# A change to a kernel

A Trainium2 kernel in raw Bass. Each change is traced through the code before it is run; then its result is given, and at the end why.

## The inputs

From the reference program:

~~~python
kernel_name = 'mk_hybrid_d1_jaxref_r8_58bbe9'
~~~

The reference program's inputs, by name, type and shape:

~~~text
L0_attn_a_x: float32 [16, 256, 128]
L0_attn_a_wq: float32 [16, 64, 128]
L0_attn_a_wk: float32 [16, 64, 128]
L0_attn_a_wv: float32 [16, 64, 128]
L0_attn_a_wo: float32 [128, 1024]
L0_attn_b_Wq: float32 [128, 128]
L0_attn_b_Wk: float32 [128, 128]
L0_attn_b_Wv: float32 [128, 128]
L0_attn_b_Wo: float32 [128, 128]
L0_attn_b_bo: float32 [128]
L0_ffn_slot_init: float32 [64, 128]
L0_ffn_w1: float32 [256, 64]
L0_ffn_b1: float32 [64]
L0_ffn_w2: float32 [64, 64]
L0_ffn_b2: float32 [64]
L0_ffn_tau: float32 [1]
L0_ffn_Wih: float32 [384, 128]
L0_ffn_Whh: float32 [384, 128]
L0_ffn_bih: float32 [384]
L0_ffn_bhh: float32 [384]
L0_ffn_wq: float32 [128, 32]
L0_ffn_bq: float32 [32]
L0_ffn_wk: float32 [128, 32]
L0_ffn_bk: float32 [32]
L0_ffn_wv: float32 [128, 128]
L0_ffn_bv: float32 [128]
L0_ffn_ln_g: float32 [128]
L0_ffn_ln_b: float32 [128]
L0_ffn_wvp: float32 [128, 128]
L0_ffn_bvp: float32 [128]
L0_ffn_wo: float32 [128, 128]
L0_ffn_bo: float32 [128]
~~~

## The kernel

This version passes the check below. Parts that the changes do not touch are left out, as marked.

~~~python
import concourse.bass as bass
from concourse import mybir
from contextlib import ExitStack
import numpy as np
F32 = mybir.dt.float32
F16 = mybir.dt.float16
BF16 = mybir.dt.bfloat16
ACT = mybir.ActivationFunctionType
ALU = mybir.AluOpType
X_AXIS = mybir.AxisListType.X
NB, SEQ, D = 16, 256, 128
NT = NB * SEQ // 128
QT = SEQ // 128
H = 16
EA = 64
EB = D // H
GA = H // 4
NS, TOPK, DQ, DH = 64, 8, D // 4, D // 2
EPS = 1e-5
V_UP = 32.0
CHUNKS = 2
CB = NB // CHUNKS
CT = CB * QT
PAIRS = CB // 2
MASKED = -1e30
LARGEST = 3e38
TAKEN = -3e38
W = EA + 1
ROLLS = H // 2
HV = 10
TB = 8
class Chain:
    def __init__(self, eng, sem):
        self.eng, self.sem, self.count, self.looped = eng, sem, 0, 0
    def link(self, ins):
        self.count += 1
        ins.then_inc(self.sem, 1)
        self.eng.wait_ge(self.sem, self.looped + self.count)
    def enter(self, trip, per):
        self.looped, self.before, self.per = trip * per, self.count, per
    def leave(self, trips):
        assert self.count - self.before == self.per, (self.count - self.before, self.per)
        self.looped, self.count = 0, self.before + trips * self.per
def a_steps(first=False, last=False):
    steps = []
    for g in range(GA):
        prepare = not (last and g == GA - 1)
        def put(cond, *new):
            steps.extend((kind, g, n) for kind, n in new if cond)
        put(True, ("exps", 0))
        put(prepare, ("qk", 0))
        put(True, ("exps", 1))
        put(prepare, ("qk", 1))
        put(True, ("mask", 0), ("exps", 2), ("mask", 1))
        put(g == 1 and not first, ("project", 0))
        put(prepare, ("max", 0), ("v", 0))
        put(True, ("mask", 2))
        put(prepare, ("max", 1))
        put(True, ("pv", 0))
        put(prepare, ("max", 2))
        put(True, ("pv", 1))
        put(not (first and g == 0), ("turn", 0))
        put(g == 1 and not last, ("norm", 0))
        put(g == 2 and not last, ("apply", 0), ("xt", 0))
        put(prepare, ("maxrow", 0))
        put(True, ("normal", 0))
    return steps
def b_steps(par, former=True, before=True, ahead=True, ahead2=True):
    one, two = ahead, ahead2
    steps = []
    def put(cond, *names):
        if cond:
            steps.extend((n[0], par, n[1]) if isinstance(n, tuple) else (n, par, 0) for n in names)
    put(True, "soft")
    put(one, "v", ("roll", 0), ("roll", 1))
    put(before, "project")
    put(former, ("gather", 1))
    put(one, ("roll", 2))
    put(before, ("projects", 1))
    put(former, "normal")
    put(one, ("roll", 3))
    put(True, "sumexp")
    put(before, ("projects", 2))
    put(one, ("roll", 4))
    put(former, "expand")
    put(True, ("weigh", 0), ("weigh", 1))
    put(before, ("projects", 3))
    put(one, ("dots", 0), ("roll", 5))
    put(before, "add")
    put(two, "norm")
    put(True, ("weigh", 2))
    put(one, ("roll", 6), ("flip", 0))
    put(two, "apply")
    put(one, ("roll", 7))
    put(two, "xt")
    put(one, ("dots", 1))
    put(True, ("gather", 0))
    put(two, "qk")
    put(one, ("flip", 1))
    return steps
A_PROLOGUE = [("norm", 3, 0), ("apply", 3, 0), ("xt", 3, 0), ("qk", 3, 0), ("qk", 3, 1), ("v", 3, 0),
              ("max", 3, 0), ("max", 3, 1), ("max", 3, 2), ("maxrow", 3, 0)]
A_EPILOGUE = [("turn", 0, 0), ("project", 0, 0)]
B_PROLOGUE = [("norm", 0, 0), ("apply", 0, 0), ("xt", 0, 0), ("qk", 0, 0), ("v", 1, 0)]
for m in range(ROLLS):
    B_PROLOGUE += [("roll", 1, m)] + ([("dots", 1, m // 4)] if m % 4 == 3 else [])
B_PROLOGUE += [("flip", 1, 0), ("flip", 1, 1), ("norm", 1, 0), ("apply", 1, 0), ("xt", 1, 0), ("qk", 1, 0)]
B_EPILOGUE = []
for par in range(2):
    B_EPILOGUE += [("project", par, 0)] + [("projects", par, m) for m in range(1, 4)] + [("add", par, 0)]
    if par == 0:
        B_EPILOGUE += [("gather", par, 1), ("normal", par, 0), ("expand", par, 0)]
R_STEPS = ("qk", "v", "turn", "project", "xt", "maxrow")
def fills_of(steps):
    return [s for s in steps if s[0] in R_STEPS]
A_PLAN = [(A_PROLOGUE, -1, None), (a_steps(first=True), 0, None), (a_steps(), 1, NB - 2),
          (a_steps(last=True), NB - 1, None), (A_EPILOGUE, NB, None)]
B_PLAN = [(B_PROLOGUE, -1, None), (b_steps(0, former=False, before=False) + b_steps(1, before=False), 0, None),
          (b_steps(0) + b_steps(1), 1, NB // 2 - 2),
          (b_steps(0, ahead2=False) + b_steps(1, ahead=False, ahead2=False), NB // 2 - 1, None),
          (B_EPILOGUE, NB // 2, None)]
F_PLAN = [("stats", 0), ("stats", 1), ("apply", 0), ("hidden", 0), ("apply", 1), ("logits", 0), ("hidden", 1),
          ("logits", 1), ("top", 0), ("alpha", 0), ("read", 0), ("top", 1), ("slots", 0), ("inputs", 0), ("alpha", 1),
          ("read", 1), ("gates", 0), ("slots", 1), ("inputs", 1)]
LATER = ["gates", "candidate", "new", "qkv", "scores", "probs", "attend", "ynorm", "values", "out"]
for n in range(1, len(LATER) + 1):
    F_PLAN += [(LATER[m], c) for m, c in ((n, 0), (n - 1, 1)) if m < len(LATER)]
class Fill:
    def __init__(self, number, looped, former):
        self.bank, self.count, self.former = number % 2, number + 1 + looped, former
def run_plan(eng, plan, do, chain=None, per=0):
    number, history = 0, []
    for steps, index, trips in plan:
        mine = fills_of(steps)
        if trips:
            assert len(mine) % 2 == 0 and [f[0] for f in history[-2:]] == mine[-2:]
            with eng.Fori(0, trips) as i:
                if chain:
                    chain.enter(i, per)
                past, k = [(f, index - 1 + i) for f in mine[-2:]], 0
                for step in steps:
                    fill = None
                    if step[0] in R_STEPS:
                        fill = Fill(number + k, i * len(mine), past[-2])
                        past.append((step, index + i))
                        k += 1
                    do(step, index + i, fill)
            if chain:
                chain.leave(trips)
            history += [(f, index + trips - 1) for f in mine]
            number += trips * len(mine)
        else:
            for step in steps:
                fill = None
                if step[0] in R_STEPS:
                    fill = Fill(number, 0, history[-2] if len(history) >= 2 else None)
                    history.append((step, index))
                    number += 1
                do(step, index, fill)
PACK_NAMES = {
# ... lines 161 to 168 left out
def build(nc, x_in, w_in, shapes, out):
    ctx = ExitStack()
    with ctx:
        def sb(name, shape, dt=F32, stage=ctx):
            return stage.enter_context(nc.sbuf_tensor(name, shape, dt))
        def sem(name):
            return ctx.enter_context(nc.semaphore(name))
# ... lines 176 to 199 left out
        X = sb("X", [128, NT, D])
        stats, mv = sb("stats", [128, NT, 6]), sb("mv", [128, NT, 2])
        veps, rstd = sb("veps", [128, NT]), sb("rstd", [128, NT])
# ... lines 203 to 207 left out
        f_xs = [sb(f"f_xs{c}", [128, CT, D + 1]) for c in range(CHUNKS)]
        f_p = [sb(f"f_p{c}", [128, PAIRS, 2 * NS]) for c in range(CHUNKS)]
        with ExitStack() as in_f:
# ... lines 211 to 214 left out
            CHUNK_BUFFERS = {
# ... lines 216 to 243 left out
        PS = [ctx.enter_context(nc.psum_tensor(f"PS{i}", [128, 512], F32)) for i in range(8)]
        R, T, M, O = PS[0:2], PS[2:4], PS[4:6], PS[6:8]
# ... lines 246 to 251 left out
        def mm3(pe, dst, ah, al, bh, bl, start, stop):
            pe.matmul(dst, ah, bh, start=start, stop=False, skip_group_check=True)
            pe.matmul(dst, ah, bl, start=False, stop=False, skip_group_check=True)
            return pe.matmul(dst, al, bh, start=False, stop=stop, skip_group_check=True)
        def wait(eng, semaphore, value):
            if not (isinstance(value, int) and value <= 0):
                eng.wait_ge(semaphore, value)
        def one_tile(t):
            return slice(t, t + 1) if isinstance(t, int) else bass.ds(t, 1)
        def norm_stats(dve, link, X, tile, n, o=0):
            for t in range(n):
                ins = dve.bn_stats(stats[:, o + t, :], X[:, one_tile(tile + t), :].rearrange("p a d -> p (a d)"))
            link(ins)
            dve.memset(gate[:, :], 0.0)
            for t in range(n):
                ins = dve.bn_aggr(mv[:, o + t, :], stats[:, o + t, :])
            return ins
        def norm_rstd(pool, link, n, o=0):
            link(pool.tensor_tensor(veps[:, o:o + n], mv[:, o:o + n, 1], eps[:, 0:n], ALU.add))
            return pool.tensor_tensor(rstd[:, o:o + n], veps[:, o:o + n], minus_half[:, 0:n], ALU.pow)
        def norm_apply(dve, X, tile, n, dst, o=0):
            for t in range(n):
                ins = dve.tensor_scalar(dst[:, t, 0:D], X[:, one_tile(tile + t), :].rearrange("p a d -> p (a d)"),
                                        mv[:, o + t, 0:1], rstd[:, o + t:o + t + 1], ALU.subtract, ALU.mult)
            return ins
        a_filled = sem("a_filled")
        a_stats, a_rstd, a_normed = sem("a_stats"), sem("a_rstd"), sem("a_normed")
        a_xh, a_xl = sem("a_xh"), sem("a_xl")
        a_hi, a_lo, a_values, a_maxrow = sem("a_hi"), sem("a_lo"), sem("a_values"), sem("a_maxrow")
        a_max_mm, a_maxed = sem("a_max_mm"), sem("a_maxed")
        a_exp_mm, a_exped, a_masked = sem("a_exp_mm"), sem("a_exped"), sem("a_masked")
        a_pv, a_normal, a_turned, a_added = sem("a_pv"), sem("a_normal"), sem("a_turned"), sem("a_added")
        def a_read(step, b):
            kind, g, j = step
            u = GA * b + g
            return {"qk": (a_lo, 2 * (u + 1) + j + 1), "v": (a_values, u + 2), "maxrow": (a_maxrow, u + 2),
                    "turn": (a_turned, u), "project": (a_added, b), "xt": (a_xl, b + 2)}[kind]
        def bank3(g, j):
            return (3 * g + j) % 2
        a_even = sem("a_even")
        def evens(u, exps):
            return 2 * u + exps + 1
        def a_tensor(pe):
            def do(step, b, fill):
                kind, g, j = step
                u = GA * b + g
# ... lines 298 to 405 left out
        def a_scalar(act):
            def do(step, b, fill):
                kind, g, j = step
                u = GA * b + g
                me, nx = g % 2, (g + 1) % 2
                if kind in ("xt", "qk", "v", "turn"):
                    act.wait_ge(a_filled, fill.count)
                    src = R[fill.bank]
                if kind == "xt":
                    act.activation(xh[:, :], src[:, 0:SEQ], ACT.Copy).then_inc(a_xh, 1)
                elif kind == "qk":
                    act.activation(a_qk_h[:, nx, j, :, :].rearrange("p z t -> p (z t)"), src[:, :],
                                   ACT.Copy).then_inc(a_hi, 1)
                elif kind == "v":
                    act.activation(a_v[:, nx, :, :, 0:EA], src[:, :].rearrange("p (t h e) -> p t h e", t=QT, h=4),
                                   ACT.Copy, scale=1.0 / V_UP).then_inc(a_values, 1)
                elif kind == "exps":
                    act.wait_ge(a_exp_mm, 3 * u + j + 1)
                    act.activation(a_p[:, me, j, :], T[bank3(g, j)][:, :], ACT.Exp,
                                   scale=EA ** -0.5).then_inc(a_exped, 1)
                elif kind == "turn":
                    c = 2 * ((g - 1) % GA)
                    act.activation(a_ot[:, c:c + 2, :], src[:, :].rearrange("p (c t) -> p c t", c=2),
                                   ACT.Copy).then_inc(a_turned, 1)
            run_plan(act, A_PLAN, do)
        def a_vector(dve, chain):
            link = chain.link
            def do(step, b, fill):
                kind, g, j = step
                u = GA * b + g
                me, nx = g % 2, (g + 1) % 2
                if kind == "norm":
                    if isinstance(b, int) and b == 0:
                        dve.wait_ge(x_late, 16)
                    norm_stats(dve, link, X, (b + 1) * QT, QT).then_inc(a_stats, 1)
                elif kind == "apply":
                    dve.wait_ge(a_rstd, b + 2)
                    norm_apply(dve, X, (b + 1) * QT, QT, xn).then_inc(a_normed, 1)
                elif kind == "xt":
                    dve.wait_ge(a_xh, b + 2)
                    dve.tensor_tensor(xl[:, :], R[fill.bank][:, 0:SEQ], xh[:, :], ALU.subtract).then_inc(a_xl, 1)
                elif kind == "qk":
                    dve.wait_ge(a_hi, 2 * (u + 1) + j + 1)
                    dve.tensor_tensor(a_qk_l[:, nx, j, :, :].rearrange("p z t -> p (z t)"), R[fill.bank][:, :],
                                      a_qk_h[:, nx, j, :, :].rearrange("p z t -> p (z t)"),
                                      ALU.subtract).then_inc(a_lo, 1)
                elif kind == "max":
                    dve.wait_ge(a_max_mm, 3 * (u + 1) + j + 1)
                    dst = a_nm[:, nx, 0, :] if j == 0 else a_nm[:, nx, 1, j - 1:4:2]
                    dve.tensor_reduce(dst, M[bank3(g + 1, j)][:, :].rearrange("p (h k) -> p h k", h=4 if j == 0 else 2),
                                      X_AXIS, ALU.max, negate=True).then_inc(a_maxed, 1)
                elif kind == "maxrow":
                    dve.wait_ge(a_filled, fill.count)
                    dve.tensor_copy(a_nmt[:, nx, :], RB16[fill.bank][0:4, 0:SEQ]).then_inc(a_maxrow, 1)
                elif kind == "mask":
                    dve.wait_ge(a_exped, 3 * u + j + 1)
                    p = a_p[:, me, j, :].rearrange("p (h q) -> p h q", h=2 if j < 2 else 4)[:, :, 0:128]
                    dve.tensor_tensor(p, p, w["limit_k"][:, 0:2 if j < 2 else 4, :], ALU.min).then_inc(a_masked, 1)
                elif kind == "normal":
                    dve.wait_ge(a_pv, 2 * u + 2)
                    for q in range(QT):
                        o = O[q][:, 0:4 * W].rearrange("p (h e) -> p h e", h=4)
                        ins = dve.reciprocal(a_rs[:, q, :], o[:, :, EA:EA + 1].rearrange("p h a -> p (h a)"))
                    link(ins)
                    for q in range(QT):
                        o = O[q][:, 0:4 * W].rearrange("p (h e) -> p h e", h=4)
                        ins = dve.tensor_tensor(a_o[:, me, q, :, :], o[:, :, 0:EA],
                                                a_rs[:, q, :].unsqueeze(2).to_broadcast([128, 4, EA]), ALU.mult)
                    ins.then_inc(a_normal, 1)
                elif kind == "project":
                    dve.wait_ge(a_filled, fill.count)
                    xb = X[:, bass.ds((b - 1) * QT, QT), :]
                    dve.tensor_tensor(xb, R[fill.bank][:, 0:SEQ].rearrange("p (t d) -> p t d", t=QT), xb,
                                      ALU.add).then_inc(a_added, 1)
            run_plan(dve, A_PLAN, do, chain, 1 + GA)
            dve.wait_ge(a_added, NB)
        def a_gpsimd(pool, chain):
            def do(step, b, fill):
                if step[0] == "norm":
                    pool.wait_ge(a_stats, b + 2)
                    norm_rstd(pool, chain.link, QT).then_inc(a_rstd, 1)
            run_plan(pool, A_PLAN, do, chain, 1)
        b_filled = sem("b_filled")
        b_stats, b_rstd, b_normed = sem("b_stats"), sem("b_rstd"), sem("b_normed")
        b_xh, b_xl, b_hi, b_lo, b_values = sem("b_xh"), sem("b_xl"), sem("b_hi"), sem("b_lo"), sem("b_values")
        b_rolled, b_multiplied, b_dotted = sem("b_rolled"), sem("b_multiplied"), sem("b_dotted")
        b_shifted, b_exped, b_weighed, b_normal = sem("b_shifted"), sem("b_exped"), sem("b_weighed"), sem("b_normal")
        b_raised, b_flipped = sem("b_raised"), sem("b_flipped")
        b_gathered, b_expanded, b_added = sem("b_gathered"), sem("b_expanded"), sem("b_added")
        def rolled_values(par, t, h0, n):
            v = b_v[:, par, t, h0:h0 + 1, 0:1]
            return bass.AP(v.tensor, v.offset, [list(v.ap[0]), [EB, n], [1, EB], [EB, H]])
        def rolled_exps(par, t, h0, n):
            x = b_e[:, par, t, 0:1, h0:h0 + 1]
            return bass.AP(x.tensor, x.offset, [list(x.ap[0]), [1, n], [0, EB], [H, H]])
        def b_read(step, i):
            kind, par, j = step
            b = 2 * i + par
            return {"qk": (b_lo, b + 3), "v": (b_values, b + 2), "project": (b_added, b - 1), "xt": (b_xl, b + 3)}[kind]
        def b_tensor(pe):
            bank = [None]
            def do(step, i, fill):
                kind, par, j = step
                b = 2 * i + par
# ... lines 510 to 575 left out
        def b_scalar(act):
            def do(step, i, fill):
                kind, par, j = step
                b = 2 * i + par
                if kind in ("xt", "qk", "v"):
                    act.wait_ge(b_filled, fill.count)
                    src = R[fill.bank]
                if kind == "xt":
                    act.activation(xh[:, :], src[:, 0:SEQ], ACT.Copy).then_inc(b_xh, 1)
                elif kind == "qk":
                    act.activation(b_qt[:, par, :], src[:, 0:SEQ], ACT.Copy)
                    act.activation(b_kh[:, par, :], src[:, SEQ:2 * SEQ], ACT.Copy).then_inc(b_hi, 1)
                elif kind == "v":
                    wait(act, b_weighed, 3 * b)
                    for n in range(2):
                        ins = act.activation(b_v[:, 1 - par, :, n * H:(n + 1) * H, :].rearrange("p t h e -> p t (h e)"),
                                             src[:, 0:SEQ].rearrange("p (t c) -> p t c", t=QT), ACT.Copy)
                    ins.then_inc(b_values, 1)
                elif kind == "dots":
                    act.wait_ge(b_dotted, 2 * (b + 1) + j + 1)
                    act.activation(b_st[:, j, :], M[j][:, :], ACT.Copy).then_inc(b_raised, 1)
                elif kind == "soft":
                    act.wait_ge(b_shifted, b + 1)
                    act.activation(b_e[:, par, :, :, :], b_e[:, par, :, :, :], ACT.Exp, scale=EB ** -0.5).then_inc(b_exped, 1)
                elif kind == "expand":
                    act.wait_ge(b_normal, b)
                    wait(act, b_added, b - 2)
                    for r in range(TB):
                        for t in range(QT):
                            ins = act.activation(b_ox[:, 1 - par, t, :, :, r], b_o[:, t, :, :].rearrange("p h e -> p e h"),
                                                 ACT.Copy, scale=w["rowmask"][:, r:r + 1])
                    ins.then_inc(b_expanded, 1)
            run_plan(act, B_PLAN, do)
        def b_vector(dve, chain):
            link, bank = chain.link, [None]
            def do(step, i, fill):
                kind, par, j = step
                b = 2 * i + par
                if kind == "norm":
                    norm_stats(dve, link, X, (b + 2) * QT, QT).then_inc(b_stats, 1)
                elif kind == "apply":
                    dve.wait_ge(b_rstd, b + 3)
                    norm_apply(dve, X, (b + 2) * QT, QT, xn).then_inc(b_normed, 1)
                elif kind == "xt":
                    dve.wait_ge(b_xh, b + 3)
                    dve.tensor_tensor(xl[:, :], R[fill.bank][:, 0:SEQ], xh[:, :], ALU.subtract).then_inc(b_xl, 1)
                elif kind == "qk":
                    dve.wait_ge(b_hi, b + 3)
                    dve.tensor_tensor(b_kl[:, par, :], R[fill.bank][:, SEQ:2 * SEQ], b_kh[:, par, :],
                                      ALU.subtract).then_inc(b_lo, 1)
                elif kind == "roll":
                    dve.wait_ge(b_rolled, ROLLS * (b + 1) + j + 1)
                    if j % 4 == 0:
                        wait(dve, b_dotted, 2 * b + j // 4 + 1)
# ... lines 630 to 654 left out
                elif kind == "gather":
                    dve.wait_ge(b_weighed, 3 * b if j else 3 * b + 1)
                    ins = dve.tensor_reduce(b_s[:, par ^ j, j, :], b_w8[:, j, :, :, :].rearrange("p h e s -> p (h e) s"),
                                            X_AXIS, ALU.add)
# ... lines 659 to 670 left out
                elif kind == "add":
                    projected, count = bank[0]
                    dve.wait_ge(b_filled, count)
                    for t in range(QT):
                        for m in range(QT):
                            xb = X[64 * t:64 * t + 64, bass.ds((b - 2) * QT + m, 1), :].rearrange("p a d -> p (a d)")
                            ins = dve.tensor_tensor(xb, projected[64 * m:64 * m + 64, t * 128:(t + 1) * 128], xb,
                                                    ALU.add)
                    ins.then_inc(b_added, 1)
            run_plan(dve, B_PLAN, do, chain, 2 * 6)
            dve.wait_ge(b_added, NB)
        def b_gpsimd(pool, chain):
            def do(step, i, fill):
                kind, par, j = step
                b = 2 * i + par
                if kind == "norm":
                    pool.wait_ge(b_stats, b + 3)
                    norm_rstd(pool, chain.link, QT).then_inc(b_rstd, 1)
                elif kind == "weigh":
                    t, heads = ((0, range(HV, H)), (1, range(0, H // 2)), (1, range(H // 2, H)))[j]
                    if j == 0:
                        pool.wait_ge(b_exped, b + 1)
                        pool.wait_ge(b_values, b + 1)
                        wait(pool, b_gathered, b)
                    elif j == 1:
                        wait(pool, b_normal, b)
                    for h in heads:
                        ins = pool.tensor_tensor(b_w8[:, t, h, :, :],
                                                 b_v[:, par, t, h:h + H, :].rearrange("p s e -> p e s"),
                                                 b_e[:, par, t, :, h].unsqueeze(1).to_broadcast([128, EB, H]), ALU.mult)
                    ins.then_inc(b_weighed, 1)
            run_plan(pool, B_PLAN, do, chain, 2)
        f = {n: sem("f_" + n) for n in (
            "stats", "rstd", "normed", "xt_mm", "xt_ev", "h_mm", "gelu", "logit_mm", "shifted", "logit_exp",
            "alpha", "alt_mm", "alt_ev", "si_mm", "si", "sit_mm", "sit", "gi_mm", "gates", "gates_tanh", "n_in",
            "n_tanh", "new", "qkv_mm", "q", "kv", "score_mm", "score", "score_exp", "prob", "pt_mm", "pt", "y_mm",
            "y", "yt_mm", "yt", "so_mm", "so", "out_mm", "added", "ystats", "yrstd")}
        GROUPS = CT // 4
        def f_order(t):
            b, q = divmod(t, QT)
            return (b // 2) * 4 + q * 2 + b % 2
        def f_plan(do, rep):
            for kind, c in F_PLAN:
                do(kind, c, c + rep * CHUNKS + 1)
        def f_banks(c):
            return PS[4 * c:4 * c + 4], (PS[6:8], PS[4:6])[c]
        def f_tensor(pe, rep):
            def do(kind, c, k):
                v = chunk[c]
                B, L = f_banks(c)
                if kind == "hidden":
                    pe.wait_ge(f["normed"], k)
                    for n in range(GROUPS):
                        wait(pe, f["xt_ev"], (k - 1) * GROUPS + n - 1 if (c or n >= 2) else 0)
                        for t in range(4):
                            ins = pe.transpose(PS[n % 2][:, t * 128:(t + 1) * 128], v["xs"][:, 4 * n + t, 0:D], ident[:, :])
                        ins.then_inc(f["xt_mm"], 1)
                        if n >= 1:
                            router(pe, c, k, n - 1)
                    router(pe, c, k, GROUPS - 1)
                elif kind == "logits":
                    for t in range(CT):
                        if t % 4 == 0:
                            pe.wait_ge(f["gelu"], (k - 1) * GROUPS + t // 4 + 1)
                        o = f_order(t)
                        ins = pe.matmul(L[o // 8][:, (o % 8) * NS:(o % 8 + 1) * NS], f_h[:, t * 128:(t + 1) * 128],
                                        w2s[:, :], start=True, stop=True)
                    ins.then_inc(f["logit_mm"], 1)
                elif kind == "read":
                    pe.wait_ge(f["alpha"], k)
                    for p in range(PAIRS):
                        for par in range(2):
                            for q in range(QT):
                                ins = pe.matmul(B[p // 2][64 * par:64 * par + 64, (p % 2) * 129:(p % 2) * 129 + 129],
                                                v["al"][:, 4 * p + 2 * q + par, :], v["xs"][:, 4 * p + 2 * par + q, :],
                                                start=q == 0, stop=q == QT - 1)
                    ins.then_inc(f["si_mm"], 1)
                    for n in range(CT // 2):
                        ins = pe.transpose(B[2 + n // 4][:, (n % 4) * 128:(n % 4 + 1) * 128],
                                           v["al"][:, 2 * n:2 * n + 2, :].rearrange("p a s -> p (a s)"), ident[:, :])
                    ins.then_inc(f["alt_mm"], 1)
                elif kind == "inputs":
                    pe.wait_ge(f["si"], k)
                    for p in range(PAIRS):
                        ins = pe.transpose(B[0][:, p * 128:(p + 1) * 128], v["si"][:, p, :], ident[:, :])
                    ins.then_inc(f["sit_mm"], 1)
                    pe.wait_ge(f["sit"], k)
                    pe.wait_ge(f["alt_ev"], k)
                    for n in range(3):
                        ins = pe.matmul(B[1 + n][:, :], w["wih_t"][:, n * 128:(n + 1) * 128], v["sit"][:, :],
                                        start=True, stop=True)
                    ins.then_inc(f["gi_mm"], 1)
                elif kind == "qkv":
                    pe.wait_ge(f["new"], k)
                    pe.matmul(B[0][0:DQ, :], w["wq"][:, :], v["sn"][:, :], start=True, stop=True)
                    pe.matmul(B[1][0:DQ, :], w["wk"][:, :], v["sn"][:, :], start=True, stop=True)
                    for p in range(PAIRS):
                        pe.matmul(B[2][:, p * 128:(p + 1) * 128], v["sn"][:, p * 128:(p + 1) * 128], w["wv"][:, :],
                                  start=True, stop=False)
                        ins = pe.matmul(B[2][:, p * 128:(p + 1) * 128], ones[0:1, :], w["bv"][:, :],
                                        start=False, stop=True)
                    ins.then_inc(f["qkv_mm"], 1)
                elif kind == "scores":
                    pe.wait_ge(f["q"], k)
                    pe.wait_ge(f["kv"], k)
                    for p in range(PAIRS):
                        for par in range(2):
                            sl = slice(p * 128 + par * 64, p * 128 + par * 64 + 64)
                            ins = pe.matmul(B[3][64 * par:64 * par + 64, p * NS:(p + 1) * NS], v["q"][:, sl], v["k"][:, sl],
                                            start=True, stop=True)
                    ins.then_inc(f["score_mm"], 1)
                elif kind == "probs":
                    pe.wait_ge(f["prob"], k)
# ... lines 784 to 814 left out
            def router(pe, c, k, n):
                pe.wait_ge(f["xt_ev"], (k - 1) * GROUPS + n + 1)
                wait(pe, f["gelu"], (k - 1) * GROUPS + n - 1 if (c or n >= 2) else 0)
                pe.matmul(PS[2 + n % 2][0:DH, :], w["w1a"][:, :], f_xt[:, n * 512:(n + 1) * 512],
                          start=True, stop=True).then_inc(f["h_mm"], 1)
            f_plan(do, rep)
        def f_scalar(act, rep):
            def do(kind, c, k):
                v = chunk[c]
                B = f_banks(c)[0]
                if kind == "hidden":
                    for n in range(GROUPS + 1):
                        if n < GROUPS:
                            act.wait_ge(f["xt_mm"], (k - 1) * GROUPS + n + 1)
                            act.activation(f_xt[:, n * 512:(n + 1) * 512], PS[n % 2][:, :], ACT.Copy).then_inc(f["xt_ev"], 1)
                        if n == 0 and c:
                            act.wait_ge(f["logit_mm"], k - 1)
                        if n >= 1:
                            act.wait_ge(f["h_mm"], (k - 1) * GROUPS + n)
                            act.activation(f_h[0:DH, (n - 1) * 512:n * 512], PS[2 + (n - 1) % 2][0:DH, :], ACT.Gelu,
                                           bias=c1[:, :]).then_inc(f["gelu"], 1)
                elif kind == "alpha":
                    act.wait_ge(f["shifted"], k)
                    act.activation(f_e[:, :, :], f_e[:, :, :], ACT.Exp).then_inc(f["logit_exp"], 1)
                elif kind == "read":
                    act.wait_ge(f["alt_mm"], k)
                    for n in range(2):
                        ins = act.activation(v["alt"][:, 4 * n:4 * n + 4, :].rearrange("p a s -> p (a s)"), B[2 + n][:, :],
                                             ACT.Copy)
                    ins.then_inc(f["alt_ev"], 1)
                elif kind == "inputs":
                    act.wait_ge(f["sit_mm"], k)
                    act.activation(v["sit"][:, :], B[0][:, :], ACT.Copy).then_inc(f["sit"], 1)
                elif kind == "gates":
                    act.wait_ge(f["gates"], k)
                    act.activation(v["r"][:, :], v["r"][:, :], ACT.Tanh, scale=0.5)
                    act.activation(v["zg"][:, :], v["zg"][:, :], ACT.Tanh, scale=0.5).then_inc(f["gates_tanh"], 1)
                elif kind == "candidate":
                    act.wait_ge(f["n_in"], k)
                    act.activation(v["n"][:, :], v["n"][:, :], ACT.Tanh, bias=w["bih"][:, 2:3]).then_inc(f["n_tanh"], 1)
                elif kind == "qkv":
                    act.wait_ge(f["qkv_mm"], k)
                    act.activation(v["q"][:, :], B[0][0:DQ, :], ACT.Identity, bias=w["bq"][:, :]).then_inc(f["q"], 1)
                elif kind == "scores":
                    act.wait_ge(f["score"], k)
                    act.activation(v["s"][:, :, :], v["s"][:, :, :], ACT.Exp, scale=DQ ** -0.5).then_inc(f["score_exp"], 1)
                elif kind == "probs":
                    act.wait_ge(f["pt_mm"], k)
                    act.activation(v["pt"][:, :], B[0][:, :], ACT.Copy).then_inc(f["pt"], 1)
                elif kind == "ynorm":
                    act.wait_ge(f["yt_mm"], k)
                    act.activation(v["yt"][:, :], B[2][:, :], ACT.Copy).then_inc(f["yt"], 1)
                elif kind == "values":
                    act.wait_ge(f["so_mm"], k)
                    act.activation(v["so"][:, :, :].rearrange("p a d -> p (a d)"), B[3][:, :], ACT.Copy).then_inc(f["so"], 1)
            f_plan(do, rep)
        def f_vector(dve, rep, chain):
            link = chain.link
            def pairs(ap):
                return ap.rearrange("p (a d) -> p a d", a=PAIRS)
            def slots(ap):
                return ap.rearrange("p (b s) -> p b s", s=NS)
            def do(kind, c, k):
                v = chunk[c]
                B, L = f_banks(c)
                if kind == "stats":
                    norm_stats(dve, link, X, c * CT, CT, c * CT).then_inc(f["stats"], 1)
                elif kind == "apply":
                    dve.wait_ge(f["rstd"], k)
                    norm_apply(dve, X, c * CT, CT, v["xs"], c * CT).then_inc(f["normed"], 1)
                elif kind == "top":
                    dve.wait_ge(f["logit_mm"], k)
                    for t in range(CT):
                        ins = dve.max(f_v8[:, t, :], L[t // 8][:, (t % 8) * NS:(t % 8 + 1) * NS])
                    link(ins)
                    for n in range(2):
                        ins = dve.tensor_tensor(f_e[:, 8 * n:8 * n + 8, :], L[n][:, :].rearrange("p (t s) -> p t s", t=8),
                                                f_v8[:, 8 * n:8 * n + 8, 0:1].to_broadcast([128, 8, NS]), ALU.subtract)
                    ins.then_inc(f["shifted"], 1)
                    for t in range(CT):
                        ins = dve.match_replace(f_z[:, t, :], f_v8[:, t, :], L[t // 8][:, (t % 8) * NS:(t % 8 + 1) * NS],
                                                TAKEN)
                    link(ins)
                elif kind == "alpha":
                    dve.wait_ge(f["logit_exp"], k)
                    link(dve.scalar_tensor_tensor(v["al"][:, :, :], f_z[:, :, :], TAKEN, f_e[:, :, :],
                                                  ALU.is_equal, ALU.mult))
                    link(dve.tensor_reduce(f_sum[:, :], v["al"][:, :, :], X_AXIS, ALU.add))
                    link(dve.reciprocal(f_sum[:, :], f_sum[:, :]))
                    dve.tensor_tensor(v["al"][:, :, :], v["al"][:, :, :], f_sum[:, :].unsqueeze(2).to_broadcast([128, CT, NS]),
                                      ALU.mult).then_inc(f["alpha"], 1)
                elif kind == "slots":
                    dve.wait_ge(f["si_mm"], k)
                    for n in range(2):
                        si = B[n][:, 0:258].rearrange("p (a d) -> p a d", a=2)
# ... lines 910 to 913 left out
                    for n in range(2):
                        si = B[n][:, 0:258].rearrange("p (a d) -> p a d", a=2)
                        ins = dve.tensor_tensor(v["si"][:, 2 * n:2 * n + 2, :], si[:, :, 0:D],
                                                v["den"][:, 2 * n:2 * n + 2].unsqueeze(2).to_broadcast([128, 2, D]), ALU.mult)
                    ins.then_inc(f["si"], 1)
                elif kind == "gates":
                    dve.wait_ge(f["gi_mm"], k)
                    for n, dst in ((0, v["r"]), (1, v["zg"])):
                        ins = dve.tensor_tensor(slots(dst[:, :]), slots(B[1 + n][:, :]),
                                                gate_h[:, n:n + 1, :].to_broadcast([128, CB, NS]), ALU.add)
                    ins.then_inc(f["gates"], 1)
                elif kind == "candidate":
                    dve.wait_ge(f["gates_tanh"], k)
                    link(dve.scalar_tensor_tensor(slots(v["t"][:, :]), slots(v["r"][:, :]), 1.0,
                                                  hn_half[:, :].unsqueeze(1).to_broadcast([128, CB, NS]),
                                                  ALU.add, ALU.mult))
                    dve.tensor_tensor(v["n"][:, :], B[3][:, :], v["t"][:, :], ALU.add).then_inc(f["n_in"], 1)
                elif kind == "new":
                    dve.wait_ge(f["n_tanh"], k)
                    link(dve.tensor_tensor(slots(v["t"][:, :]), w["slot_t"][:, :].unsqueeze(1).to_broadcast([128, CB, NS]),
                                           slots(v["n"][:, :]), ALU.subtract))
                    link(dve.scalar_tensor_tensor(v["zg"][:, :], v["zg"][:, :], 1.0, v["t"][:, :], ALU.add, ALU.mult))
                    dve.scalar_tensor_tensor(v["sn"][:, :], v["zg"][:, :], 0.5, v["n"][:, :],
                                             ALU.mult, ALU.add).then_inc(f["new"], 1)
                elif kind == "qkv":
                    dve.wait_ge(f["qkv_mm"], k)
                    dve.tensor_scalar(v["k"][:, :], B[1][0:DQ, :], w["bk"][:, :], None, ALU.add)
                    dve.tensor_copy(v["v"][:, :, :], pairs(B[2][:, :])).then_inc(f["kv"], 1)
                elif kind == "scores":
                    dve.wait_ge(f["score_mm"], k)
                    sc = pairs(B[3][:, 0:PAIRS * NS])
                    link(dve.tensor_reduce(v["m"][:, :], sc, X_AXIS, ALU.max))
                    dve.tensor_tensor(v["s"][:, :, :], sc, v["m"][:, :].unsqueeze(2).to_broadcast([128, PAIRS, NS]),
                                      ALU.subtract).then_inc(f["score"], 1)
                elif kind == "probs":
                    dve.wait_ge(f["score_exp"], k)
                    link(dve.tensor_reduce(v["rs"][:, :], v["s"][:, :, :], X_AXIS, ALU.add))
                    link(dve.reciprocal(v["rs"][:, :], v["rs"][:, :]))
                    for par in range(2):
                        p = slice(64 * par, 64 * par + 64)
                        ins = dve.tensor_tensor(v["p"][p, :, par * NS:(par + 1) * NS], v["s"][p, :, :],
                                                v["rs"][p, :].unsqueeze(2).to_broadcast([64, PAIRS, NS]), ALU.mult)
                    ins.then_inc(f["prob"], 1)
                elif kind == "attend":
                    dve.wait_ge(f["y_mm"], k)
                    y = pairs(B[1][:, :])
                    for p in range(PAIRS):
                        ins = dve.bn_stats(stats[:, c * CT + p, :], y[:, p, :])
                    link(ins)
                    for p in range(PAIRS):
                        ins = dve.bn_aggr(mv[:, c * CT + p, :], stats[:, c * CT + p, :])
                    ins.then_inc(f["ystats"], 1)
                elif kind == "ynorm":
                    dve.wait_ge(f["yrstd"], k)
                    for p in range(PAIRS):
                        n = c * CT + p
                        ins = dve.tensor_scalar(v["y"][:, p, :], pairs(B[1][:, :])[:, p, :], mv[:, n, 0:1], rstd[:, n:n + 1],
                                                ALU.subtract, ALU.mult)
                    ins.then_inc(f["y"], 1)
                elif kind == "out":
                    for n in range(4):
                        pp, par = divmod(n, 2)
                        dve.wait_ge(f["out_mm"], (k - 1) * 4 + n + 1)
                        t = c * CT + 8 * pp
                        xs = X[:, t:t + 8, :].rearrange("p (a r q) d -> p a r (q d)", a=2, r=2)[:, :, par, :]
                        dve.tensor_tensor(xs, B[n][:, :].rearrange("p (a e) -> p a e", a=2), xs,
                                          ALU.add).then_inc(f["added"], 1)
            f_plan(do, rep)
            dve.wait_ge(f["added"], (rep + 1) * CHUNKS * 4)
        def f_gpsimd(pool, rep, chain):
            def do(kind, c, k):
                if kind == "stats":
                    pool.wait_ge(f["stats"], k)
                    norm_rstd(pool, chain.link, CT, c * CT).then_inc(f["rstd"], 1)
                elif kind == "attend":
                    pool.wait_ge(f["ystats"], k)
                    norm_rstd(pool, chain.link, PAIRS, c * CT).then_inc(f["yrstd"], 1)
            f_plan(do, rep)
        def set_tensor(pe):
            pe.wait_ge(w_loaded, 16 * 2)
            for n in range(3):
                pe.matmul(PS[4][:, n * NS:(n + 1) * NS], w["whh_t"][:, n * 128:(n + 1) * 128], w["slot_t"],
                          start=True, stop=True)
            pe.matmul(PS[5][:, 0:1], w["slot"], ones[0:NS, 0:1], start=True, stop=True)
            pe.matmul(PS[6][:, 0:1], w["wvp"], w["ln_b"], start=True, stop=True)
            pe.matmul(PS[7][:, 0:128], w["wvp_t"], w["wo"], start=True, stop=True).then_inc(set_mm, 1)
            pe.wait_ge(set_ev, 1)
            pe.matmul(PS[4][0:DH, 0:1], w["w1b"], slot_mean[:, :], start=True, stop=True)
            pe.matmul(PS[5][0:1, 0:128], cmid[:, :], w["wo"], start=True, stop=True).then_inc(set_mm, 1)
            pe.wait_ge(consts_set, 1)
        def set_vector(dve, link):
# ... lines 1005 to 1020 left out
            dve.tensor_tensor(c1[:, :], PS[4][0:DH, 0:1], w["b1"], ALU.add)
            dve.tensor_tensor(crow[:, :], PS[5][0:1, 0:128], w["bo"], ALU.add).then_inc(consts_set, 1)
        block = ctx.enter_context(nc.Block())
        @block.sync
        def _(sp):
            early = 2 * QT
            sp.dma_start(X[:, 0:early, :], x_in[:, 0:early, :]).then_inc(x_early, 16)
            for n in ("first", "masks", "limit"):
                sp.dma_start(packs[n][:, :], w_in[n]).then_inc(a_loaded, 16)
            sp.dma_start(X[:, early:NT, :], x_in[:, early:NT, :]).then_inc(x_late, 16)
            for n in ("rest", "rolls"):
                sp.dma_start(packs[n][:, :], w_in[n]).then_inc(w_loaded, 16)
            for c in range(CHUNKS):
                sp.wait_ge(f["added"], (CHUNKS + c + 1) * 4)
                sp.dma_start(out[:, c * CT:(c + 1) * CT, :], X[:, c * CT:(c + 1) * CT, :]).then_inc(stored, 16)
            sp.wait_ge(stored, 16 * CHUNKS)
        @block.gpsimd
        def _(pool):
# ... lines 1039 to 1053 left out
        def _(act):
            act.wait_ge(dve_set, 1)
            a_scalar(act)
            act.wait_ge(consts_set, 1)
            f_scalar(act, 0)
            b_scalar(act)
            f_scalar(act, 1)
# ... lines 1061 to 1079 left out
        def _(pe):
            pe.wait_ge(pool_set, 1)
            pe.wait_ge(dve_set, 1)
            a_tensor(pe)
            set_tensor(pe)
            f_tensor(pe, 0)
            b_tensor(pe)
            f_tensor(pe, 1)
def token_of_partition():
    return np.array([16 * h + 8 * t + r for t in range(2) for h in range(8) for r in range(8)])
# ... lines 1090 to 1109 left out
def kernel(**inputs):
    import concourse.bacc as bacc
    from concourse.bass_utils import run_bass_kernel_spmd
    def get(name):
        return np.asarray(inputs[name])
    def ffn(name):
        return get("L0_ffn_" + name)
    def column(v):
        return v.reshape(-1, 1)
    def flat_t(v):
        return v.reshape(H * EA, D).T
# ... lines 1121 to 1145 left out
    x_in = nc.dram_tensor("x_dram", list(x.shape), F32, kind="ExternalInput").ap()
    w_in = {}
    for pack, names in PACK_NAMES.items():
# ... lines 1149 to 1155 left out
        w_in[pack] = nc.dram_tensor(pack + "_dram", list(a.shape), mybir.dt.from_np(a.dtype), kind="ExternalInput").ap()
    out = nc.dram_tensor("out_dram", list(x.shape), F32, kind="ExternalOutput").ap()
# ... lines 1158 to 1163 left out
~~~

## The check

Each version is built for the chip and then run in the instruction-level simulator with its race detector on. The run must end, and the outputs must be finite and agree with the reference within bounds. A version can fail by a data race, a semaphore race, a deadlock, NaN or inf, wrong values, a read of memory that it has not written, or a refusal by the build. The simulator fills memory that was never written with NaN and refuses most reads of bytes that still belong to an earlier tile. The race detector takes semaphore waits and drains, with what follows from them, as order. Queue order serves between TensorE's matmuls and transposes, except in the row-tile case below; on another engine it does not order a compute instruction's write after an earlier compute instruction's read, whatever the distance. It also counts as data races, when nothing orders them, two engines on one PSUM bank and 32-partition quadrant, reads included; two matmuls from different row tiles of one tiling mode into one bank and quadrant; and two Pool instructions in which different Q7 cores both read or both write the same 16 partitions, the cores being counted from each operand's start partition. A wait on an engine's compute instruction covers its earlier compute instructions. Most reads of SBUF or PSUM bytes last written under another tensor's name are refused, padding included.

## Change 1, to the kernel above

~~~diff
--- before.py
+++ after.py
@@ -64,6 +64,8 @@
         put(g == 2 and not last, ("apply", 0), ("xt", 0))
         put(prepare, ("maxrow", 0))
         put(True, ("normal", 0))
+        put(last and g == 2, ("ffn_stats", 0))
+        put(last and g == 3, ("ffn_apply", 0))
     return steps
 def b_steps(par, former=True, before=True, ahead=True, ahead2=True):
     one, two = ahead, ahead2
@@ -105,11 +107,9 @@
 for m in range(ROLLS):
     B_PROLOGUE += [("roll", 1, m)] + ([("dots", 1, m // 4)] if m % 4 == 3 else [])
 B_PROLOGUE += [("flip", 1, 0), ("flip", 1, 1), ("norm", 1, 0), ("apply", 1, 0), ("xt", 1, 0), ("qk", 1, 0)]
-B_EPILOGUE = []
-for par in range(2):
-    B_EPILOGUE += [("project", par, 0)] + [("projects", par, m) for m in range(1, 4)] + [("add", par, 0)]
-    if par == 0:
-        B_EPILOGUE += [("gather", par, 1), ("normal", par, 0), ("expand", par, 0)]
+B_EPILOGUE = ([("project", 0, 0)] + [("projects", 0, m) for m in range(1, 4)] +
+              [("gather", 0, 1), ("normal", 0, 0), ("ffn_stats", 0, 0), ("add", 0, 0), ("expand", 0, 0),
+               ("ffn_apply", 0, 0), ("project", 1, 0)] + [("projects", 1, m) for m in range(1, 4)] + [("add", 1, 0)])
 R_STEPS = ("qk", "v", "turn", "project", "xt", "maxrow")
 def fills_of(steps):
     return [s for s in steps if s[0] in R_STEPS]
@@ -119,7 +119,7 @@
           (b_steps(0) + b_steps(1), 1, NB // 2 - 2),
           (b_steps(0, ahead2=False) + b_steps(1, ahead=False, ahead2=False), NB // 2 - 1, None),
           (B_EPILOGUE, NB // 2, None)]
-F_PLAN = [("stats", 0), ("stats", 1), ("apply", 0), ("hidden", 0), ("apply", 1), ("logits", 0), ("hidden", 1),
+F_PLAN = [("stats", 1), ("hidden", 0), ("apply", 1), ("logits", 0), ("hidden", 1),
           ("logits", 1), ("top", 0), ("alpha", 0), ("read", 0), ("top", 1), ("slots", 0), ("inputs", 0), ("alpha", 1),
           ("read", 1), ("gates", 0), ("slots", 1), ("inputs", 1)]
 LATER = ["gates", "candidate", "new", "qkv", "scores", "probs", "attend", "ynorm", "values", "out"]
@@ -274,6 +274,21 @@
                 ins = dve.tensor_scalar(dst[:, t, 0:D], X[:, one_tile(tile + t), :].rearrange("p a d -> p (a d)"),
                                         mv[:, o + t, 0:1], rstd[:, o + t:o + t + 1], ALU.subtract, ALU.mult)
             return ins
+        f = {n: sem("f_" + n) for n in (
+            "stats", "rstd", "normed", "xt_mm", "xt_ev", "h_mm", "gelu", "logit_mm", "shifted", "logit_exp",
+            "alpha", "alt_mm", "alt_ev", "si_mm", "si", "sit_mm", "sit", "gi_mm", "gates", "gates_tanh", "n_in",
+            "n_tanh", "new", "qkv_mm", "q", "kv", "score_mm", "score", "score_exp", "prob", "pt_mm", "pt", "y_mm",
+            "y", "yt_mm", "yt", "so_mm", "so", "out_mm", "added", "ystats", "yrstd")}
+        def early_norm(dve, link, kind, rep):
+            k = rep * CHUNKS + 1
+            if kind == "ffn_stats":
+                norm_stats(dve, link, X, 0, CT, CT).then_inc(f["stats"], 1)
+            else:
+                dve.wait_ge(f["rstd"], k)
+                norm_apply(dve, X, 0, CT, f_xs[0], CT).then_inc(f["normed"], 1)
+        def early_rstd(pool, link, rep):
+            pool.wait_ge(f["stats"], rep * CHUNKS + 1)
+            norm_rstd(pool, link, CT, CT).then_inc(f["rstd"], 1)
         a_filled = sem("a_filled")
         a_stats, a_rstd, a_normed = sem("a_stats"), sem("a_rstd"), sem("a_normed")
         a_xh, a_xl = sem("a_xh"), sem("a_xl")
@@ -434,7 +449,9 @@
                 kind, g, j = step
                 u = GA * b + g
                 me, nx = g % 2, (g + 1) % 2
-                if kind == "norm":
+                if kind in ("ffn_stats", "ffn_apply"):
+                    early_norm(dve, link, kind, 0)
+                elif kind == "norm":
                     if isinstance(b, int) and b == 0:
                         dve.wait_ge(x_late, 16)
                     norm_stats(dve, link, X, (b + 1) * QT, QT).then_inc(a_stats, 1)
@@ -481,7 +498,9 @@
             dve.wait_ge(a_added, NB)
         def a_gpsimd(pool, chain):
             def do(step, b, fill):
-                if step[0] == "norm":
+                if step[0] == "ffn_stats":
+                    early_rstd(pool, chain.link, 0)
+                elif step[0] == "norm":
                     pool.wait_ge(a_stats, b + 2)
                     norm_rstd(pool, chain.link, QT).then_inc(a_rstd, 1)
             run_plan(pool, A_PLAN, do, chain, 1)
@@ -611,7 +630,9 @@
             def do(step, i, fill):
                 kind, par, j = step
                 b = 2 * i + par
-                if kind == "norm":
+                if kind in ("ffn_stats", "ffn_apply"):
+                    early_norm(dve, link, kind, 1)
+                elif kind == "norm":
                     norm_stats(dve, link, X, (b + 2) * QT, QT).then_inc(b_stats, 1)
                 elif kind == "apply":
                     dve.wait_ge(b_rstd, b + 3)
@@ -683,7 +704,9 @@
             def do(step, i, fill):
                 kind, par, j = step
                 b = 2 * i + par
-                if kind == "norm":
+                if kind == "ffn_stats":
+                    early_rstd(pool, chain.link, 1)
+                elif kind == "norm":
                     pool.wait_ge(b_stats, b + 3)
                     norm_rstd(pool, chain.link, QT).then_inc(b_rstd, 1)
                 elif kind == "weigh":
@@ -700,11 +723,6 @@
                                                  b_e[:, par, t, :, h].unsqueeze(1).to_broadcast([128, EB, H]), ALU.mult)
                     ins.then_inc(b_weighed, 1)
             run_plan(pool, B_PLAN, do, chain, 2)
-        f = {n: sem("f_" + n) for n in (
-            "stats", "rstd", "normed", "xt_mm", "xt_ev", "h_mm", "gelu", "logit_mm", "shifted", "logit_exp",
-            "alpha", "alt_mm", "alt_ev", "si_mm", "si", "sit_mm", "sit", "gi_mm", "gates", "gates_tanh", "n_in",
-            "n_tanh", "new", "qkv_mm", "q", "kv", "score_mm", "score", "score_exp", "prob", "pt_mm", "pt", "y_mm",
-            "y", "yt_mm", "yt", "so_mm", "so", "out_mm", "added", "ystats", "yrstd")}
         GROUPS = CT // 4
         def f_order(t):
             b, q = divmod(t, QT)
@@ -878,10 +896,10 @@
                 v = chunk[c]
                 B, L = f_banks(c)
                 if kind == "stats":
-                    norm_stats(dve, link, X, c * CT, CT, c * CT).then_inc(f["stats"], 1)
+                    norm_stats(dve, link, X, c * CT, CT).then_inc(f["stats"], 1)
                 elif kind == "apply":
                     dve.wait_ge(f["rstd"], k)
-                    norm_apply(dve, X, c * CT, CT, v["xs"], c * CT).then_inc(f["normed"], 1)
+                    norm_apply(dve, X, c * CT, CT, v["xs"]).then_inc(f["normed"], 1)
                 elif kind == "top":
                     dve.wait_ge(f["logit_mm"], k)
                     for t in range(CT):
@@ -984,7 +1002,7 @@
             def do(kind, c, k):
                 if kind == "stats":
                     pool.wait_ge(f["stats"], k)
-                    norm_rstd(pool, chain.link, CT, c * CT).then_inc(f["rstd"], 1)
+                    norm_rstd(pool, chain.link, CT).then_inc(f["rstd"], 1)
                 elif kind == "attend":
                     pool.wait_ge(f["ystats"], k)
                     norm_rstd(pool, chain.link, PAIRS, c * CT).then_inc(f["yrstd"], 1)
~~~

### Trace

1. The diff, in order.
- `a_steps`: adds `ffn_stats` after g=2 and `ffn_apply` after g=3, last batch only.
- `B_EPILOGUE`: rewritten; gather and normal move before `add` 0, with `ffn_stats`, `expand` and `ffn_apply` before `project` 1.
- `F_PLAN`: loses `("stats", 0)` and `("apply", 0)`.
- Dict `f` moves up; `early_norm` and `early_rstd` are new (X tiles 0..15, slots 16..31 of stats, mv, veps, rstd; `f_xs[0]`; semaphores stats, rstd, normed).
- `a_vector`, `a_gpsimd`, `b_vector`, `b_gpsimd`: dispatch of the new steps.
- `f_vector`, `f_gpsimd`: chunk 1 statistics now use slots 0..15.

2. Shapes. CB=8 and CT=16, NT=32. `stats[:, o + t, :]` with o=16, t=0..15 ends at slot 31, inside [128, 32, 6]. `norm_apply(dve, X, 0, CT, f_xs[0], CT)` writes `dst[:, t, 0:D]` of [128, 16, 129]. The operands are SBUF for DVE and Pool, all legal. The `eps[:, 0:n]` width of 16 equals that of the removed call.

3. Is X chunk 0 final when read? In A at b=15, `project` has already handled batches 0..14, and chunk 0 is batches 0..7. The epilogue adds tiles 30 and 31. In B, epilogue `add` 0 has b=16, hence batch 14 (tiles 28, 29), and `add` 1 batch 15. Chunk 0 was completed trips earlier, and DVE's later `link(ins)` waits cover those writes. The input DMAs were waited for at `x_early` and `x_late`. Closed.

4. Semaphore values. Rep 0: early stats raises `f["stats"]` to 1, Pool waits for 1 and raises rstd to 1, and `ffn_apply` raises normed to 1. `("stats", 1)` has k=2. Rep 1: early k = 1*2+0+1 = 3, then chunk 1 k=4. Every former increment has exactly one successor. The `link` calls sit outside Fori sections, so `chain.leave` still counts 5, 12, 1 and 2.

5. Could Pool and DVE block each other? In B's epilogue DVE `gather` waits for `b_weighed` 48; Pool has issued all weighs (3 per batch, 16 batches) before its wait for stats 3. Then rstd 3 follows. `expand` on ACT waits for `b_normal` 16 and `b_added` 14; the latter is reached by the `add` at b=15, before the epilogue. No cycle.

6. Slots. Rep 0 `attend` of chunk 1 uses slots 16..19; rep 1 early work rewrites them. DVE waited for yrstd before `ynorm`, later DVE links cover the `ynorm` reads, and Pool's rewrite follows stats 3. Chunk 1's new slots 0..15 overlap the stage norms' 0..1 and chunk 0 `attend`'s 0..3. DVE's apply waits for rstd, its next link covers that apply, and Pool waits for stats or ystats. Both reuses are ordered.

7. `f_xs[0]` is entered on `ctx`, outside `in_f`, so it stays allocated through A and B. Rep 0's PE readers end before `si_mm`, which DVE waits for. The ones column is set in lines left out; the new write touches only 0:D.

8. What did the position of the `normed` increment guard? PE's first act in `hidden` is `pe.wait_ge(f["normed"], k)`, after which it writes `PS[n % 2]`, the R banks. Before the change that increment came after `dve.wait_ge(b_added, NB)`, so it also covered all R reads by DVE. For c=0, the other wait is `(k - 1) * GROUPS + n - 1 if (c or n >= 2) else 0`, so n=0 and n=1 wait for nothing more.

9. Rep 0 under that question. Between `a_tensor` and `f_tensor(pe, 0)` stands `set_tensor`, ending in `pe.wait_ge(consts_set, 1)`. That increment is made by DVE in `set_vector`, which uses results PE computes after `a_tensor`; its call site is left out. If it follows `a_vector`, as the PE order suggests, it covers the last A `project` read of R. No failure is shown there.

10. Rep 1. PE runs `b_tensor(pe)` then `f_tensor(pe, 1)` with no setup between. Bank numbers from `run_plan`: the prologue has xt, qk, v, xt, qk = 5 fills; the first section has 3+3, making 11. The loop has 8 fills times 6 trips, making 59; the last section has v, project, project, making 62. Epilogue `project` 0 is fill 62 in bank 0, and `project` 1 is fill 63 in bank 1, count 64.

11. DVE's order is now `add` 0 (reads PS[0]), `ffn_apply` (normed to 3), then `add` 1 after `b_filled` 64 (reads PS[1]). At n=0 PE transposes into PS[0]; `add` 0 precedes the increment of normed, so it is covered. At n=1 PE transposes into PS[1], columns 0..511 on all partitions, needing only normed 3. `add` 1 reads `projected[64 * m:64 * m + 64, t * 128:(t + 1) * 128]` of that bank. Its increment `b_added` 16 comes after normed 3.

12. Could another line close it? `b_filled` 64 orders `project` 1 before the add, not the add before the transposes. The `xt_ev` wait is 0 for n=1, and `router` 0 is called after those transposes. `b_read` gives `"project": (b_added, b - 1)`, confirming that this R bank is held until the add, but it is consulted for a later B fill, and none follows fill 63. The printed F steps never wait for `b_added` on PE. The end of `b_tensor` is left out; a final wait there cannot be excluded, though the old `normed` wait made one unnecessary.

13. Does timing or the chip help? The Trainium skill's page "PSUM — Partial Sum Buffer" says a TensorE write and a VectorE read on one bank and quadrant collide instead of being arbitrated. Here even the bytes overlap, columns 0..255. PE is likely to reach the transposes while DVE is only starting `add` 1.

14. Remaining places. Gather and normal already stand between `project` and `add` in `b_steps`, so `bank[0]` survives them. `ffn_*` kinds match no branch in the scalar engine's functions; PE's dispatch is left out. Removing chunk 0's F steps leaves chunk 1's wait values valid.

15. Weighing. Scratch slots, counts and X all hold. The early `normed` increment drops the order between the last B `add` and the n=1 transposes of rep 1's `hidden` 0 in PS[1]. On the printed lines nothing orders them, so the forecast is a data race, subject to the unseen end of `b_tensor`.

Verdict before the run: it fails with a data race (chance of passing: 22 in 100).

### Result

The version failed with a data race.

~~~text
PsumBankConflict: PSUM bank conflict (core 0): DVE READ(PS1) and the earlier PE WRITE(PS1) both use PSUM bank 1, partitions 0-31, and nothing orders them: the earlier instruction is PE instruction #6890 and engine DVE is only synchronized with PE instructions through #6882.
Prior Instruction I-5053 :  PE Matmult out=[dt.float32@PS1_set+384:[[512, 128], [1, 128]]] in=[dt.float32@w_first_set:[[3200, 128], [1, 128]], dt.float32@f_xs0_set+903:[[2064, 128], [1, 128]]] start_tensor_calc=True stop_tensor_calc=True is_transpose=True tile_size=(128, 128) tile_position=(0, 0)  update:S[f_xt_mm]++1
Current Instruction I-2394 : DVE TensorTensor wait:S[b_filled]>=64 out=[dt.float32@X_set+3840:[[4096, 64], [1, 128]]] in=[dt.float32@PS1_set:[[512, 64], [1, 128]], dt.float32@X_set+3840:[[4096, 64], [1, 128]]] op=AluOpType.add 
~~~

## Trying a fix

Steps 8 to 12 found this. `PS1_set+384` with `f_xs0_set+903` (7 * 129) is transpose t=3 of n=1; `X_set+3840` is tile 30 in the last `add`. Its `b_filled` wait reaches PE #6882, eight instructions before #6890. PE needs the last add's count before n=1.

~~~diff
--- before.py
+++ after.py
@@ -741,4 +741,6 @@
                     for n in range(GROUPS):
                         wait(pe, f["xt_ev"], (k - 1) * GROUPS + n - 1 if (c or n >= 2) else 0)
+                        if c == 0 and n == 1:
+                            pe.wait_ge((a_added, b_added)[rep], NB)
                         for t in range(4):
                             ins = pe.transpose(PS[n % 2][:, t * 128:(t + 1) * 128], v["xs"][:, 4 * n + t, 0:D], ident[:, :])
~~~

`b_added` 16 comes with the add that reads PS[1], so the n=1 transposes now follow it. In rep 0 the last `project` is fill 351, also bank 1, and `a_added` 16 guards it explicitly. DVE reaches either count without any F result, so no deadlock should arise. PS[0] stays covered by the `add` before normed. The remaining risk is a reuse in left-out lines that the old normed order also guarded. Chance of passing: 88 in 100.

The patched version passed the check.

The run confirms that waiting for the last add before n=1 closes the fault in the simulator; the patched version was not run on a chip. The patch cures it. It gives up the overlap of the last B `add` with the transposes from n=1 on, while those of n=0 and the early norm stay ahead. The rep 0 wait was not tested alone and is likely redundant. The printed code shows no other place to mend. On the deadlock argument: before either count DVE does wait for `f["rstd"]`, in `ffn_apply`, which Pool raises once DVE's own `f["stats"]` has come; neither count needs anything from the `hidden` step that waits for it.

## Why change 1 failed

The deciding rule, in the check and on the PSUM page, is that two engines must not use one bank and quadrant with nothing to order them. Before the change, `normed` rose only after `dve.wait_ge(b_added, NB)`, which held PE back from both R banks.

A chip can be harmed too, depending on when PE gets there: the PSUM page reports error 1004 and wrong data on collision, and transposes that run before the add has read overwrite the columns 0..255 that it needs.

The trace in hindsight. The forecast was right. Step 8 found the lost cover, and steps 10 to 12 decided it. The recount agrees with the trace: 5 + 6 + 8*6 + 3 = 62 fills stand before the epilogue.

Step 12 left the end of `b_tensor` open; the result shows that no wait there orders the pair. Step 9 rested on the left-out call site of `set_vector`. The report names only the B phase, so rep 0 was likely ordered; the patched version adds a wait for `a_added` there as well.

To carry over. When a producer step is moved ahead of other work on its engine, list what its semaphore increment also covered for the waiting engine, here the last reads of the PSUM banks that the consumer overwrites, and find another wait for each that it no longer covers.
